# A change to a kernel

A Trainium2 kernel in raw Bass. Each change is traced through the code before it is run; then its result is given, and at the end why.

## The inputs

From the reference program:

~~~python
kernel_name = 'mk_flamingo_gated_d2_seqx_r4_a4b20e'
~~~

The reference program's inputs, by name, type and shape:

~~~text
x: float32 [16, 256, 256]
ctx_1024: float32 [16, 256, 256]
itok_BxSx2_0_63: int32 [16, 256, 2]
mask_Bx1xSxS2_ik1: int32 [16, 1, 256, 256]
g_xattn: float32 [2]
g_ffn: float32 [2]
L0_xattn_Wq: float32 [256, 256]
L0_xattn_bq: float32 [256]
L0_xattn_Wk: float32 [256, 256]
L0_xattn_bk: float32 [256]
L0_xattn_Wv: float32 [256, 256]
L0_xattn_bv: float32 [256]
L0_xattn_Wp: float32 [256, 256]
L0_xattn_bp: float32 [256]
L0_ffn_gate_w: float32 [8, 256]
L0_ffn_gate_bias: float32 [8]
L0_ffn_w1: float32 [8, 512, 256]
L0_ffn_w2: float32 [8, 256, 512]
L0_ffn_w3: float32 [8, 512, 256]
L0_ffn_sw1: float32 [512, 256]
L0_ffn_sw2: float32 [256, 512]
L0_ffn_sw3: float32 [512, 256]
L1_xattn_W_q: float32 [256, 1024]
L1_xattn_b_q: float32 [1024]
L1_xattn_W_k: float32 [256, 1024]
L1_xattn_b_k: float32 [1024]
L1_xattn_W_v: float32 [256, 1024]
L1_xattn_b_v: float32 [1024]
L1_xattn_W_o: float32 [1024, 256]
L1_xattn_b_o: float32 [256]
L1_ffn_clip_x: float32 [1]
L1_ffn_clip_down: float32 [1]
L1_ffn_w_gate: float32 [704, 256]
L1_ffn_w_up: float32 [704, 256]
L1_ffn_w_down: float32 [256, 704]
~~~

## The kernel

This version passes the check below. Parts that the changes do not touch are left out, as marked.

~~~python
import concourse.bass as bass
from concourse import mybir
from contextlib import ExitStack
import math
import numpy as np
F32 = mybir.dt.float32
F16 = mybir.dt.float16
BF16 = mybir.dt.bfloat16
I32 = mybir.dt.int32
U32 = mybir.dt.uint32
ACT = mybir.ActivationFunctionType
ALU = mybir.AluOpType
AX = mybir.AxisListType
B, S, D = 16, 256, 256
P = 128
TILES = B * S // P
KD = D // P
H = 16
EPS = 1e-5
ROUND = 1.5 * 2.0 ** 23
class Counter:
    def __init__(self, sem, per, start=1):
        self.sem, self.per, self.start = sem, per, start
    def wait(self, eng, b, k):
        eng.wait_ge(self.sem, b * self.per + k + self.start)
class Chain:
    def __init__(self, sem, per):
        self.sem, self.per = sem, per
    def begin(self, b):
        self.b, self.k = b, 0
    def link(self, eng, ins):
        self.k += 1
        ins.then_inc(self.sem, 1)
        eng.wait_ge(self.sem, self.b * self.per + self.k)
    def end(self):
        assert self.k == self.per, (self.k, self.per)
class Scope:
    taken = []
    def __init__(self, nc, ctx, tag):
        self.nc, self.ctx, self.tag = nc, ctx, tag
    def sb(self, name, shape, dt=F32):
        return self.ctx.enter_context(self.nc.sbuf_tensor(f"{self.tag}_{name}", shape, dt))
    def ps(self, name, shape, dt=F32):
        return self.ctx.enter_context(self.nc.psum_tensor(f"{self.tag}_{name}", shape, dt))
    def sem(self, name):
        sem = self.nc.alloc_semaphore(f"{self.tag}_{name}")
        Scope.taken.append(sem)
        return sem
    def counter(self, name, per, start=1):
        sig = Counter(self.sem(name), per, start)
        if start:
            self.nc.sync.sem_inc(sig.sem, start)
        return sig
    def chain(self, name, per):
        return Chain(self.sem(name), per)
def end_of_part(nc):
    nc.clear_and_free_semaphores(list(Scope.taken))
    Scope.taken.clear()
    nc.all_engine_barrier()
def three_products(nc, out, a_hi, a_lo, b_hi, b_lo, chunks):
    n = 0
    last = None
    for kt in range(chunks):
        for a, b in ((a_hi, b_hi), (a_hi, b_lo), (a_lo, b_hi)):
            last = nc.tensor.matmul(out, a(kt), b(kt), start=(n == 0), stop=(n == 3 * chunks - 1))
            n += 1
    return last
# ... lines 68 to 77 left out
    cs = s.sb("cs", [P, TILES, 2, 4])
# ... lines 79 to 116 left out
            def link(ins):
                ch.link(dve, ins)
# ... lines 119 to 151 left out
def tile_stats(nc, X, st, t):
    return nc.vector.bn_stats(st[:, bass.ds(t, 1), :].rearrange("p a s -> p (a s)"), X[:, bass.ds(t, 1), :].rearrange("p a d -> p (a d)"))
def layernorm_stats(nc, ctx, tag, X, st, mean, rstd, whole=False):
# ... lines 155 to 159 left out
    stats_done, steps, var_ready, root_ready = s.sem("stats_done"), s.sem("steps"), s.sem("var_ready"), s.sem("root_ready")
# ... lines 161 to 171 left out
            def link(ins):
                ch.link(dve, ins)
# ... lines 174 to 191 left out
def load_split(nc, ctx, tag, jobs, width, beside=None):
    s = Scope(nc, ctx, tag)
    NS = min(len(jobs), 4)
    stage = [s.sb(f"stage{i}", [P, width]) for i in range(NS)]
# ... lines 196 to 225 left out
        for plan in plans:
# ... lines 227 to 230 left out
    def run(steps_front, steps_back):
        for k in range(max(len(steps_front), len(steps_back))):
            if k < len(steps_front):
                steps_front[k]()
            if k < len(steps_back):
                steps_back[k]()
# ... lines 237 to 243 left out
def attention0(nc, ctx, X, mean, rstd, ctxT_d, w_d, bias_d, consts):
# ... lines 245 to 247 left out
    W = {n: (s.sb(f"w{n}h", [P, KD * D], F16), s.sb(f"w{n}l", [P, KD * D], F16)) for n in "qkvp"}
# ... lines 249 to 251 left out
    Wv = {n: tuple(t[:].rearrange("p (k n) -> p k n", k=KD) for t in W[n]) for n in "qkvp"}
    GW = 64
    MROW = 32
    PAIRS = H // 2
# ... lines 256 to 258 left out
    xh, xl = s.sb("xh", [P, KD, S], F16), s.sb("xl", [P, KD, S], F16)
# ... lines 260 to 276 left out
    pF = [s.ps(f"pF{i}", [P, 512]) for i in range(2)]
# ... lines 278 to 283 left out
    consts_in, cleared, keys_cleared = s.sem("consts_in"), s.sem("cleared"), s.sem("keys_cleared")
    ctx_in, ctx_hi, ctx_lo = s.counter("ctx_in", 16), s.counter("ctx_hi", 1), s.counter("ctx_lo", 1)
    xn_ready, x_hi, x_lo = s.counter("xn_ready", 1), s.counter("x_hi", 1), s.counter("x_lo", 1)
# ... lines 287 to 299 left out
    TURNS, AHEAD = 14, 7
    def front_order(steps, scores, last, ahead=[]):
# ... lines 302 to 306 left out
    with nc.Block() as block:
# ... lines 308 to 447 left out
            def front(b, par):
                def inputs():
                    f_full.wait(act, b, 1)
                    nc.scalar.activation(xh[:].rearrange("p k t -> p (k t)"), pF[0][:], ACT.Copy).then_inc(x_hi.sem, 1)
                def k_copies():
                    for q in range(4):
                        f_full.wait(act, b, 5 + q)
                        for h in range(2):
                            last = nc.scalar.activation(K32[par][h][64 * h:64 * h + 64, 2 * q:2 * q + 2, :].rearrange("p a t -> p (a t)"),
                                                        K_BANKS[q][64 * h:64 * h + 64, :], ACT.Copy)
                        last.then_inc(k32_ready.sem, 1)
                def q32_copies():
                    for q in range(4):
                        f_full.wait(act, b, 11 + q)
                        nc.scalar.activation(Q32[par][:, 2 * q:2 * q + 2, :].rearrange("p a t -> p (a t)"), Q32_BANKS[q],
                                             ACT.Copy).then_inc(q32_ready.sem, 1)
                return front_order([inputs, none, k_copies], None, q32_copies, ahead(b))
            def back(b, par):
                def exps(p2):
                    pv_full.wait(act, b, max(p2 // 2 - 1, 0))
                    for h in (2 * p2, 2 * p2 + 1):
                        t_full.wait(act, b, h + 1)
                        nc.scalar.activation(PT[h % 8][:], pT[h % 2][:], ACT.Exp, scale=float(dh) ** -0.5).then_inc(p_ready.sem, 1)
                def finish():
                    g_full.wait(act, b, 3)
                    nc.scalar.activation(oh[:].rearrange("p k t -> p (k t)"), pG[:], ACT.Copy).then_inc(o_hi.sem, 1)
                return back_order(exps, None, 0, [none, finish, none])
# ... lines 475 to 477 left out
        def _(dve):
# ... lines 479 to 495 left out
                def link(ins):
                    front_steps.link(dve, ins)
# ... lines 498 to 565 left out
            def back(b, par):
# ... lines 567 to 583 left out
                def residual():
# ... lines 585 to 590 left out
                    back_steps.end()
                return back_order(None, out, 0, [normalise, low, residual])
# ... lines 593 to 599 stand in the diff
    INNER = H * dh
    PAIRS = H // 2
# ... lines 602 to 621 stand in the diff
    bo = s.sb("bo", [P, D])
    ctxin = s.sb("ctxin", [P, KD, S])
    ch, cl = [s.sb(f"ch{i}", [P, KD, S], F16) for i in range(2)], [s.sb(f"cl{i}", [P, KD, S], F16) for i in range(2)]
    xn = s.sb("xn", [P, 2, D])
    xh, xl = s.sb("xh", [P, KD, S], F16), s.sb("xl", [P, KD, S], F16)
    maskin = s.sb("maskin", [P, 2, S], I32)
    maskq = [s.sb(f"maskq{i}", [P, 2, S], BF16) for i in range(2)]
    k32, q32 = [s.sb(f"k32{i}", [P, 2, S]) for i in range(2)], [s.sb(f"q32{i}", [P, 2, S]) for i in range(2)]
    QN, KN = [s.sb(f"QN{i}", [P, PAIRS, S], F16) for i in range(2)], [s.sb(f"KN{i}", [P, PAIRS, S], F16) for i in range(2)]
    VH, VL = [s.sb(f"VH{i}", [P, 2, INNER], F16) for i in range(2)], [s.sb(f"VL{i}", [P, 2, INNER], F16) for i in range(2)]
    NM, SM, RS = [s.sb(f"NM{i}", [P, 2]) for i in range(4)], [s.sb(f"SM{i}", [P, 2]) for i in range(4)], [s.sb(f"RS{i}", [P, 2]) for i in range(4)]
    P32 = [s.sb(f"P32{i}", [P, 2, S]) for i in range(4)]
# ... lines 634 to 649 stand in the diff
    v_hi, v_lo = s.counter("v_hi", 4), s.counter("v_lo", 4)
    s_full, s_max, e_ready, r_ready, n_ready = (s.counter(n, UNITS) for n in ("s_full", "s_max", "e_ready", "r_ready", "n_ready"))
    t_full, p_hi, p_lo = (s.counter(n, UNITS) for n in ("t_full", "p_hi", "p_lo"))
# ... lines 653 to 658 left out
    def plan(*parts):
        turns = {}
        for t, do in parts:
            turns.setdefault(t, []).append(do)
        return turns
    def run(turns, *plans):
        for t in range(turns):
            for p in plans:
                for do in p.get(t, []):
                    do()
    def later(p):
# ... lines 670 to 688 stand in the diff
            sp.dma_start(bqk[:, 0, :], bias_d["q"]).then_inc(consts_in, 16)
            sp.dma_start(bqk[:, 1, :], bias_d["k"]).then_inc(consts_in, 16)
            sp.dma_start(bvt[:], bias_d["v"]).then_inc(consts_in, 16)
            sp.dma_start(bo[:], bias_d["o"].partition_broadcast(P)).then_inc(consts_in, 16)
            src = ctxT_d.rearrange("(k p) t -> p k t", p=P)
            mq = mask_d.rearrange("(t p) k -> p t k", p=P)
            def stack(b, par):
                ctx_lo.wait(sp, b, 0)
                sp.dma_start(ctxin[:], src[:, :, bass.ts(b, S)]).then_inc(ctx_in.sem, 16)
# ... lines 698 to 707 left out
                for half in range(2):
                    qk_split.wait(sp, b, 4 + 2 * half + 2)
                    pr = slice(4 * half, 4 * half + 4)
                    for a in range(2):
                        r = slice(64 * a, 64 * a + 64)
                        sp.dma_start(QS[par][a][0:64, pr, :], QN[0][r, pr, :]).then_inc(stacked[half].sem, 16)
                        sp.dma_start(QS[par][a][64:P, pr, :], QN[1][r, pr, :]).then_inc(stacked[half].sem, 16)
            with sp.Fori(0, B // 2) as i:
                stack(i * 2, 0)
# ... lines 717 to 722 stand in the diff
                    nc.gpsimd.tensor_tensor(cl[par][:], ctxin[:], ch[par][:], ALU.subtract).then_inc(ctx_lo.sem, 1)
                def split(n):
                    q = n % 4
                    pr = slice(2 * q, 2 * q + 2)
                    dst, src, flat = ((KN, k32, k_flat), (QN, q32, q_flat))[n // 4]
# ... lines 728 to 730 left out
                    nc.gpsimd.tensor_copy(dst[0][:, pr, :], src[q % 2][:]).then_inc(qk_high.sem, 1)
                    qk_high.wait(pool, b, n + 1)
                    nc.gpsimd.tensor_tensor(dst[1][:, pr, :], src[q % 2][:], dst[0][:, pr, :], ALU.subtract).then_inc(qk_split.sem, 1)
                def make_mask():
# ... lines 735 to 737 left out
                    nc.gpsimd.tensor_scalar(maskq[par][:], maskin[:], 0.0, MASKED, ALU.is_equal, ALU.mult).then_inc(masks.sem, 1)
# ... lines 739 to 741 left out
            def back(b, par):
                def normalise(u):
                    r_ready.wait(pool, b, u + 1)
                    nc.gpsimd.nop(nofuse=True)
                    for a in range(2):
# ... lines 747 to 755 stand in the diff
                for v, w in ((bvh, 0), (bvh, 1), (bvl, 0)):
                    last = nc.tensor.matmul(pG[:, 0:D], v[:, p2:p2 + 1].broadcast_to([P, P]), Wv["o"][w][:, p2, :],
                                            start=(n == 0), stop=(n == 3 * PAIRS - 1))
                    n += 1
            last.then_inc(folds, 1)
# ... lines 761 to 775 stand in the diff
                def keys(q, a):
# ... lines 777 to 782 stand in the diff
                            k_flat.wait(pe, b, q - 1)
                    chunk(1 + q, Wv["k"], ch[par], cl[par], q, a)
# ... lines 785 to 791 left out
                def values(n, kt):
                    j, half = n // 2, n % 2
                    if kt == 0:
                        if n < 2:
                            q_flat.wait(pe, b, 3 + n)
                        else:
# ... lines 798 to 804 stand in the diff
                return plan((START, inputs), *[(KEYS[i], lambda i=i: keys(i // 2, i % 2)) for i in range(8)],
                            *[(QUERIES[i], lambda i=i: queries(i // 2, i % 2)) for i in range(8)],
                            *[(VALUES[i], lambda i=i: values(i // 2, i % 2)) for i in range(8)])
            def back(b, par):
# ... lines 809 to 842 left out
                def project(p2):
# ... lines 844 to 846 left out
                    for j in range(2):
                        ts = slice(j * P, (j + 1) * P)
# ... lines 849 to 851 left out
                    if p2 == PAIRS - 1:
                        last.then_inc(g_full.sem, 1)
                return plan(*[(u, lambda u=u: scores(u)) for u in range(UNITS)],
# ... lines 855 to 861 stand in the diff
            nc.scalar.activation(bvh[:], bvt[:], ACT.Copy).then_inc(folds, 1)
            nc.scalar.activation(bqk[:, 0, :], bqk[:, 0, :], ACT.Copy, scale=-float(dh) ** -0.5).then_inc(folds, 1)
            act.wait_ge(folds, 2)
            def front(b, par):
                def context_high():
                    ctx_in.wait(act, b, 16)
                    if not isinstance(b, int) or b > 1:
                        f_full.wait(act, b, -f_full.per)
# ... lines 870 to 882 stand in the diff
                    j, half = n // 2, n % 2
# ... lines 884 to 890 stand in the diff
                def exps(u):
                    s_max.wait(act, b, u + 1)
# ... lines 893 to 896 left out
                def high(u):
# ... lines 898 to 901 left out
                    nc.scalar.activation(PH[p2 % 2][:, :, :, j * P:(j + 1) * P].rearrange("p a k q -> p (a k) q"),
                                         pT[u % 2][:].rearrange("p a k q -> p (a k) q"), ACT.Copy).then_inc(p_hi.sem, 1)
                def out_high(p2):
                    pv_full.wait(act, b, p2 + 1)
                    nc.scalar.activation(oh[p2 % 2][:], pO[:], ACT.Copy, scale=1.0 / LIFT).then_inc(o_hi.sem, 1)
# ... lines 907 to 913 stand in the diff
            dve.wait_ge(folds, 2)
            nc.vector.tensor_tensor(bvl[:], bvt[:], bvh[:], ALU.subtract).then_inc(folded, 1)
# ... lines 916 to 921 stand in the diff
                        f_full.wait(dve, b, 1 - f_full.per)
# ... lines 923 to 946 stand in the diff
                def maxima(u):
                    s_full.wait(dve, b, u + 1)
                    if u == 0:
                        masks.wait(dve, b, 1)
                    t_full.wait(dve, b, u - 3) if u > 2 or not isinstance(b, int) or b else None
# ... lines 952 to 968 left out
                def finish():
                    g_full.wait(dve, b, 1)
                    nc.vector.tensor_tensor(proj[:], pG[:].rearrange("p (t d) -> p t d", t=2),
                                                                 bo[:].unsqueeze(1).broadcast_to([P, 2, D]), ALU.add).then_inc(g_out.sem, 1)
                    g_out.wait(dve, b, 1)
                    xb = X[:, bass.ds(2 * b, 2), :].rearrange("p t d -> p (t d)")
                    nc.vector.scalar_tensor_tensor(xb, proj[:].rearrange("p t d -> p (t d)"), gates[:, 1:2], xb, ALU.mult, ALU.add)\
                        .then_inc(x_done.sem, 1)
# ... lines 977 to 983 stand in the diff
SLOT_TILES = TOPK * TILES + NE
def moe_router(nc, ctx, X, mean, rstd, XT, gwh, gwl, rows_d, L, consts):
# ... lines 986 to 991 left out
    xt_full, xt_ready, l_full, l_out = s.counter("xt_full", 1), s.counter("xt_ready", 1), s.counter("l_full", 1), s.counter("l_out", 1)
# ... lines 993 to 1090 left out
    before, ones = s.sb("before", [P, P], BF16), s.sb("ones", [P, P], BF16)
# ... lines 1092 to 1134 left out
            def link(ins):
                ch.link(dve, ins)
# ... lines 1137 to 1197 left out
def slot_table(nc, ctx, slots_d, tok, POS, IDS, ident):
    s = Scope(nc, ctx, "st")
    NB = 4
    zero = s.sb("zero", [SLOT_TILES, P])
    back = s.sb("back", [SLOT_TILES, P])
    idx = [s.sb(f"idx{i}", [P, 1], U32) for i in range(NB)]
# ... lines 1204 to 1213 left out
    def on_pool(pool):
        nc.gpsimd.memset(zero[:], 0.0).then_inc(zero_ready, 1)
        pool.wait_ge(zeroed, 16)
        def scatter(i, first):
            for q in range(NB):
                k, half = q % TOPK, q // TOPK
# ... lines 1220 to 1238 left out
    def on_dve(dve):
        dve.wait_ge(ids_full, 1)
        nc.vector.tensor_copy(IDS[:], pI[:])
    return on_sync, on_pool, on_pe, on_dve
def steps_of(eng, n, step):
    step(0, 0, lambda d: d // 4, True, False)
    with eng.Fori(0, n // 4 - 1) as i:
        for u in range(1, 5):
# ... lines 1247 to 1253 stand in the diff
    hh, hl = s.sb("hh", [P, FK, P], F16), s.sb("hl", [P, FK, P], F16)
    pG, pU, pH = s.ps("pG", [P, F0]), s.ps("pU", [P, F0]), s.ps("pH", [P, FK * P])
# ... lines 1256 to 1260 left out
    if routed:
        IDS, ETAB, rows_d, y_d = routed
        idx = [s.sb(f"idx{i}", [P, 1], U32) for i in range(4)]
# ... lines 1264 to 1266 left out
        pX = s.ps("pX", [P, 2, KD, P], F16)
        idx_ready = s.counter("idx_ready", 1)
# ... lines 1269 to 1278 stand in the diff
                    nc.gpsimd.nop(nofuse=True)
                    nc.gpsimd.indirect_dma_start(out=xg[q][:].rearrange("p a d -> p (a d)"), out_offset=None, in_=rows_d,
                                                 in_offset=bass.IndirectOffsetOnAxis(ap=idx[q][:], axis=0))\
# ... lines 1282 to 1291 stand in the diff
                with sp.Fori(0, n // 4) as i:
                    for q in range(4):
                        st = i * 4 + q
                        y_out.wait(sp, st, 1)
                        sp.dma_start(yv[bass.ds(st, 1), :, :].rearrange("a p d -> (a p) d"), yb[q][:]).then_inc(stored[q].sem, 16)
# ... lines 1297 to 1306 left out
        def _(pe):
# ... lines 1308 to 1325 left out
            def step(st, q, turn, first, last_one):
                if routed:
# ... lines 1328 to 1332 left out
                    src = xt[q % 2]
# ... lines 1334 to 1354 left out
        def _(act):
            def step(st, q, turn, first, last_one):
                gate_full.wait(act, st, 1)
                h_ready.wait(act, st, 0)
# ... lines 1359 to 1365 stand in the diff
                xt_full.wait(dve, st, 1)
                nc.vector.tensor_copy(xt[q % 2][:], pX[:]).then_inc(xt_ready.sem, 1)
# ... lines 1368 to 1375 left out
            def step(st, q, turn, first, last_one):
                if routed:
                    if first:
                        xt_copy(0, 0)
                    if not last_one:
                        up_full.wait(dve, st, 0)
                        xt_copy(st + 1, q + 1)
                up_full.wait(dve, st, 1)
                silu_ready.wait(dve, st, 1)
                ht_full.wait(dve, st, 0)
                nc.vector.tensor_tensor(h[:], SG[:], pU[:], ALU.mult).then_inc(h_ready.sem, 1)
                if not first:
                    result(st - 1, (q - 1) % 4, turn(-1))
                hh_ready.wait(dve, st, 1)
                nc.vector.tensor_tensor(hl[:].rearrange("p k t -> p (k t)"), pH[:], hh[:].rearrange("p k t -> p (k t)"),
                                        ALU.subtract).then_inc(hl_ready.sem, 1)
                if last_one:
                    result(st, q, turn(0))
            steps_of(dve, n, step)
# ... lines 1395 to 1446 stand in the diff
    IDS = s.sb("IDS", [P, SLOT_TILES], U32)
    flat = "p k n -> p (k n)"
    with ExitStack() as c2:
        load_split(nc, c2, "wg", [(gw_d.rearrange("(k p) n -> p k n", p=P), gw[0][:].rearrange(flat), gw[1][:].rearrange(flat))], KD * NE)
    with ExitStack() as c2:
        jobs = [(w_d[n][e].rearrange("(k p) n -> p k n", p=P), W[n][0][:, e, :, :].rearrange(flat), W[n][1][:, e, :, :].rearrange(flat))
# ... lines 1453 to 1456 left out
    with ExitStack() as c2:
        moe_route(nc, c2, L, gb_d, consts[7], consts, tok, POS, GW, ETAB)
    with ExitStack() as c2:
# ... lines 1460 to 1466 stand in the diff
BLK = 512
QMAX = 127.0
# ... lines 1469 to 1577 left out
        col_ready, row_full, top_ready, all_full, st = (s.sem(f"{name}{x}") for x in ("col", "rowf", "topr", "allf", "st"))
# ... lines 1579 to 1583 left out
        def on_dve(dve, scale_done):
            ch = Chain(st, 0)
            ch.begin(0)
            dve.wait_ge(row_full, 1)
            nc.vector.reduce_max(top[:], pR[:], AX.X).then_inc(top_ready, 1)
            dve.wait_ge(all_full, 1)
            ch.link(dve, nc.vector.tensor_tensor(scale[:, which:which + 1], pB[:], sig[:, which:which + 1], ALU.mult))
            ch.link(dve, nc.vector.tensor_scalar(scale[:, which:which + 1], scale[:, which:which + 1], 1.0 / QMAX, None, ALU.mult))
            nc.vector.reciprocal(inv[:, which:which + 1], scale[:, which:which + 1]).then_inc(scale_done, 1)
# ... lines 1593 to 1601 left out
        q_ready, xt_full, xt_out = s2.counter("q_ready", 1), s2.counter("xt_full", 1), s2.counter("xt_out", 1)
        keep = s.ctx
        s.ctx = c2
        col_ready, scale_pe, scale_dve = scale_steps("a", 0, mcol[:])
        s.ctx = keep
# ... lines 1607 to 1685 left out
        scales, cleared = s2.sem("scales"), s2.sem("cleared")
# ... lines 1687 to 1741 left out
        hq_ready, y_full, scaled, added = s2.counter("hq_ready", 1), s2.counter("y_full", 2), s2.counter("scaled", 2), s2.counter("added", 2)
        stored = s2.sem("stored")
        keep = s.ctx
        s.ctx = c2
        col_ready, scale_pe, scale_dve = scale_steps("b", 1, hcol[:])
        s.ctx = keep
# ... lines 1748 to 1817 left out
def network(nc, out_d, scratch, x_d, ctxT_d, itok_d, mask_d, g_x_d, g_f_d, w0, b0, wm, gate_w_d, gate_b_d, w1, b1, wf, clip_d):
    with ExitStack() as ctx:
        s = Scope(nc, ctx, "g")
        X = s.sb("X", [P, TILES, D])
        consts = (s.sb("ident", [P, P]), s.sb("ident16", [P, P], F16), s.sb("identb", [P, P], BF16), s.sb("is0", [P, 1]),
                  s.sb("not0", [P, 1]), s.sb("cosT", [P, TILES, H]), s.sb("sinT", [P, TILES, H]), s.sb("gates", [P, 4]))
        POS, GW = s.sb("POS", [P, TOPK, TILES], U32), s.sb("GW", [P, TOPK, TILES])
        st, mean, rstd = s.sb("st", [P, TILES, 6]), s.sb("mean", [P, TILES]), s.sb("rstd", [P, TILES])
# ... lines 1826 to 1829 left out
        with ExitStack() as c2:
            attention0(nc, c2, X, mean, rstd, ctxT_d, w0, b0, consts)
        end_of_part(nc)
# ... lines 1833 to 1843 stand in the diff
            ffn1(nc, c2, X, mean, rstd, wf, clip_d, out_d, consts)
def kernel(**inputs):
# ... lines 1846 to 1849 left out
    def given(name, a):
        arrays[name] = np.ascontiguousarray(a)
        return nc.dram_tensor(name, arrays[name].shape, mybir.dt.from_np(arrays[name].dtype), kind="ExternalInput").ap()
# ... lines 1853 to 1861 left out
    wm = {}
    for n in ("w1", "w3", "w2"):
        routed = given(f"m{n}", v[f"L0_ffn_{n}"].transpose(0, 2, 1))
        shared = given(f"ms{n}", v[f"L0_ffn_s{n}"].T)
        wm[n] = [routed[e, :, :] for e in range(NE)] + [shared]
    gate_w, gate_b = given("gate_w", v["L0_ffn_gate_w"].T), given("gate_bias", v["L0_ffn_gate_bias"])
    w1 = {n: given(f"w1{n}", v[f"L1_xattn_W_{n}"]) for n in "qkvo"}
    b1 = {n: given(f"b1{n}", v[f"L1_xattn_b_{n}"].reshape(H // 2, P).T if n in "qkv" else v[f"L1_xattn_b_{n}"]) for n in "qkvo"}
    wf = {n[0]: given(f"wf{n}", v[f"L1_ffn_w_{n}"]) for n in ("gate", "up", "down")}
    clip = (given("clip_x", v["L1_ffn_clip_x"]), given("clip_down", v["L1_ffn_clip_down"]))
    scratch = (nc.dram_tensor("rows", [B * S, 2 * D], F16, kind="Internal").ap(),
               nc.dram_tensor("slots", [SLOT_TILES * P, 1], F32, kind="Internal").ap(),
               nc.dram_tensor("ys", [SLOT_TILES * P, D], F32, kind="Internal").ap())
# ... lines 1875 to 1878 left out
~~~

## The check

Each version is built for the chip and then run in the instruction-level simulator with its race detector on. The run must end, and the outputs must be finite and agree with the reference within bounds. A version can fail by a data race, a semaphore race, a deadlock, NaN or inf, wrong values, a read of memory that it has not written, or a refusal by the build. The simulator fills memory that was never written with NaN and refuses most reads of bytes that still belong to an earlier tile.

## Change 1, to the kernel above

~~~diff
--- before.py
+++ after.py
@@ -593,7 +593,7 @@
             normalised(0, True)
             pipeline(dve, front, back)
             x_done.wait(dve, B, 0)
-def attention1(nc, ctx, X, mean, rstd, ctxT_d, mask_d, w_d, bias_d, consts, combine):
+def attention1(nc, ctx, X, XW, ctxT_d, mask_d, bias_d, consts, POS, GW, y_d):
     ident, ident16, identb, is0, not0, cosT, sinT, gates = consts
     s = Scope(nc, ctx, "a1")
     dh = 64
@@ -602,20 +602,11 @@
     UNITS = 2 * PAIRS
     LIFT = 4096.0
     MASKED = 2.0 ** 40
-    W = {n: (s.sb(f"w{n}h", [P, KD * INNER], F16), s.sb(f"w{n}l", [P, KD * INNER], F16)) for n in "qkvo"}
     QS = [[s.sb(f"QS{i}{a}", [P, PAIRS, S], F16) for a in range(2)] for i in range(2)]
     KD2 = [[s.sb(f"KD{i}{a}", [P, PAIRS, S], F16) for a in range(2)] for i in range(2)]
     KZ = [[s.sb(f"KZ{i}{a}", [P, PAIRS, S], F16) for a in range(2)] for i in range(2)]
-    with ExitStack() as c2:
-        on_pool, add_share = moe_combine(nc, c2, X, *combine)
-        def on_dve(dve, n, jobs):
-            nc.vector.memset(KZ[n // 2][n % 2][64:P, :, :], 0.0)
-            add_share(dve, n, jobs)
-        beside = (on_pool, on_dve)
-        load_split(nc, c2, "w1", [(w_d[n].rearrange("(k p) n -> p k n", p=P), W[n][0][:], W[n][1][:]) for n in "qkvo"], KD * INNER, beside)
-    with ExitStack() as c2:
-        layernorm_stats(nc, c2, "l2", X, combine[0], mean, rstd)
-    Wv = {n: tuple(t[:].rearrange("p (k n) -> p k n", k=PAIRS if n == "o" else KD) for t in W[n]) for n in "qkvo"}
+    Wv = {n: tuple(XW[:, 2 * i + part, :].rearrange("p (k n) -> p k n", k=PAIRS if n == "o" else KD) for part in range(2))
+          for i, n in enumerate("qkvo")}
     bqk = s.sb("bqk", [P, 2, PAIRS])
     bvt = s.sb("bvt", [P, PAIRS])
     bvh, bvl = s.sb("bvh", [P, PAIRS], F16), s.sb("bvl", [P, PAIRS], F16)
@@ -634,16 +625,25 @@
     PH, PL = [s.sb(f"PH{i}", [P, 2, 2, S], F16) for i in range(2)], [s.sb(f"PL{i}", [P, 2, 2, S], F16) for i in range(2)]
     oh, ol = [s.sb(f"oh{i}", [P, S], F16) for i in range(2)], [s.sb(f"ol{i}", [P, S], F16) for i in range(2)]
     proj = s.sb("proj", [P, 2, D])
+    pick = [[s.sb(f"pick{i}{q}", [P, 1], U32) for q in range(2 * TOPK)] for i in range(2)]
+    routed = [[s.sb(f"routed{i}{q}", [P, D]) for q in range(2 * TOPK)] for i in range(2)]
+    bn = s.sb("bn", [P, 2, 6])
+    moments = [s.sb(f"moments{i}", [P, 2, 2]) for i in range(2)]
+    rstd = [s.sb(f"rstd{i}", [P, 2]) for i in range(2)]
+    var, root, corr = s.sb("var", [P, 2]), s.sb("root", [P, 2]), s.sb("corr", [P, 2])
     pF = [s.ps(f"pF{i}", [P, 512]) for i in range(2)]
     pS = [s.ps(f"pS{i}", [P, 2, S]) for i in range(2)]
     pT = [s.ps(f"pT{i}", [P, 2, 2, P]) for i in range(2)]
     pO = s.ps("pO", [P, S])
     pG = s.ps("pG", [P, 512])
-    consts_in, folded, folds = s.sem("consts_in"), s.sem("folded"), s.sem("folds")
+    consts_in, cleared, folded, folds = s.sem("consts_in"), s.sem("cleared"), s.sem("folded"), s.sem("folds")
     ctx_in, mask_in = s.counter("ctx_in", 16), s.counter("mask_in", 16)
     ctx_hi, ctx_lo, masks = s.counter("ctx_hi", 1), s.counter("ctx_lo", 1), s.counter("masks", 1)
     xn_ready, x_hi, x_lo = s.counter("xn_ready", 1), s.counter("x_hi", 1), s.counter("x_lo", 1)
     f_full = s.counter("f_full", 13)
+    pick_ready, gathered = s.counter("pick_ready", 4), [s.counter(f"gathered{i}", 64, start=0) for i in range(2)]
+    combined, var_ready, root_ready = s.counter("combined", 1), s.counter("var_ready", 1), s.counter("root_ready", 1)
+    comb_steps = s.chain("comb_steps", 7)
     k_flat, q_flat = s.counter("k_flat", 4), s.counter("q_flat", 4)
     qk_high, qk_split = s.counter("qk_high", 8), s.counter("qk_split", 8)
     stacked = [s.counter(f"stacked{half}", 160) for half in range(2)]
@@ -670,19 +670,25 @@
         return {t - UNITS: p[t] for t in p if t >= UNITS}
     def now(p):
         return {t: p[t] for t in p if t < UNITS}
-    def batches(eng, front, back):
-        def step(new, old, soon):
+    def batches(eng, comb, front, back):
+        def step(new, old, *soon):
             (new_low, new_first), (old_low, old_first) = new, old
             run(UNITS, later(old_low), now(new_low), now(new_first), later(old_first), *soon)
         idle = ({}, {})
-        run(UNITS, now(front(0, 0)))
-        step(back(0, 0), idle, (later(front(0, 0)), now(front(1, 1))))
-        with eng.Fori(0, B // 2 - 1) as i:
-            b = i * 2
-            step(back(b + 1, 1), back(b, 0), (later(front(b + 1, 1)), now(front(b + 2, 0))))
-            step(back(b + 2, 0), back(b + 1, 1), (later(front(b + 2, 0)), now(front(b + 3, 1))))
-        step(back(B - 1, 1), back(B - 2, 0), (later(front(B - 1, 1)),))
-        step(idle, back(B - 1, 1), ())
+        run(UNITS, comb(0, 0, 0))
+        run(UNITS, now(front(0, 0)), comb(1, 1, 0))
+        step(back(0, 0), idle, later(front(0, 0)), now(front(1, 1)), comb(2, 0, 1))
+        with eng.Fori(0, B // 2 - 2) as i:
+            b = i * 2 + 1
+            step(back(b, 1), back(b - 1, 0), later(front(b, 1)), now(front(b + 1, 0)), comb(b + 2, 1, i + 1))
+            step(back(b + 1, 0), back(b, 1), later(front(b + 1, 0)), now(front(b + 2, 1)), comb(b + 3, 0, i + 2))
+        step(back(B - 3, 1), back(B - 4, 0), later(front(B - 3, 1)), now(front(B - 2, 0)), comb(B - 1, 1, B // 2 - 1))
+        step(back(B - 2, 0), back(B - 3, 1), later(front(B - 2, 0)), now(front(B - 1, 1)))
+        step(back(B - 1, 1), back(B - 2, 0), later(front(B - 1, 1)))
+        step(idle, back(B - 1, 1))
+    def uncombined(b, par, turn):
+        return {}
+    GATHER, ADD, ROOT, REFINE = 8, 12, 13, 15
     with nc.Block() as block:
         @block.sync
         def _(sp):
@@ -717,6 +723,25 @@
                 stack(i * 2 + 1, 1)
         @block.gpsimd
         def _(pool):
+            for z in (z for zs in KZ for z in zs):
+                nc.gpsimd.memset(z[64:P, :, :], 0.0).then_inc(cleared, 1)
+            pool.wait_ge(cleared, 4)
+            def comb(b, par, turn):
+                def gathers():
+                    if not isinstance(b, int) or b > 1:
+                        combined.wait(pool, b, -1)
+                    for q in range(2 * TOPK):
+                        nc.gpsimd.tensor_copy(pick[par][q][:], POS[:, q % TOPK, bass.ds(2 * b + q // TOPK, 1)]).then_inc(pick_ready.sem, 1)
+                    pick_ready.wait(pool, b, 4)
+                    nc.gpsimd.nop(nofuse=True)
+                    for q in range(2 * TOPK):
+                        nc.gpsimd.indirect_dma_start(out=routed[par][q][:], out_offset=None, in_=y_d,
+                                                     in_offset=bass.IndirectOffsetOnAxis(ap=pick[par][q][:], axis=0)).then_inc(gathered[par].sem, 16)
+                def inverse_root():
+                    var_ready.wait(pool, b, 1)
+                    nc.gpsimd.nop(nofuse=True)
+                    nc.gpsimd.tensor_scalar(root[:], var[:], -0.5, None, ALU.pow).then_inc(root_ready.sem, 1)
+                return plan((GATHER, gathers), (ROOT, inverse_root))
             def front(b, par):
                 def context_low():
                     ctx_hi.wait(pool, b, 1)
@@ -747,9 +772,10 @@
                         last = nc.gpsimd.tensor_scalar(P32[u % 4][:, a, :], P32[u % 4][:, a, :], RS[u % 4][:, a:a + 1], LIFT, ALU.mult, ALU.mult)
                     last.then_inc(n_ready.sem, 1)
                 return plan(*[(u + LAG_R, lambda u=u: normalise(u)) for u in range(UNITS)]), {}
-            batches(pool, front, back)
+            batches(pool, comb, front, back)
         @block.tensor
         def _(pe):
+            pe.wait_ge(cleared, 4)
             pe.wait_ge(folded, 1)
             n = 0
             for p2 in range(PAIRS):
@@ -761,15 +787,16 @@
             def front(b, par):
                 def inputs():
                     xn_ready.wait(pe, b, 1)
-                    v_lo.wait(pe, b, 0)
+                    if not isinstance(b, int) or b:
+                        v_lo.wait(pe, b, -1)
                     for kt in range(KD):
                         for j in range(2):
-                            last = nc.tensor.transpose(pF[0][:, kt * S + j * P:kt * S + (j + 1) * P],
+                            last = nc.tensor.transpose(pF[par][:, kt * S + j * P:kt * S + (j + 1) * P],
                                                        xn[:, j, kt * P:(kt + 1) * P], ident[:])
                     last.then_inc(f_full.sem, 1)
                 def chunk(job, wt, ah, al, q, a):
                     m = slice((2 * q + a) * P, (2 * q + a + 1) * P)
-                    last = three_products(nc, pF[job % 2][:, a * S:(a + 1) * S], lambda kt: wt[0][:, kt, m], lambda kt: wt[1][:, kt, m],
+                    last = three_products(nc, pF[(job + par) % 2][:, a * S:(a + 1) * S], lambda kt: wt[0][:, kt, m], lambda kt: wt[1][:, kt, m],
                                           lambda kt: ah[:, kt, :], lambda kt: al[:, kt, :], KD)
                     if a == 1:
                         last.then_inc(f_full.sem, 1)
@@ -777,6 +804,7 @@
                     if a == 0:
                         if q == 0:
                             ctx_lo.wait(pe, b, 1)
+                            v_lo.wait(pe, b, 0)
                         elif q == 1:
                             x_lo.wait(pe, b, 1)
                         else:
@@ -798,7 +826,7 @@
                             v_lo.wait(pe, b, n - 1)
                     ts, cs = slice(j * P, (j + 1) * P), slice(half * 512, half * 512 + 512)
                     for i, (c, w) in enumerate(((ch, 0), (ch, 1), (cl, 0))):
-                        last = nc.tensor.matmul(pF[(9 + n) % 2][:], c[par][:, kt, ts], Wv["v"][w][:, kt, cs],
+                        last = nc.tensor.matmul(pF[(9 + n + par) % 2][:], c[par][:, kt, ts], Wv["v"][w][:, kt, cs],
                                                 start=(kt == 0 and i == 0), stop=(kt == 1 and i == 2))
                     if kt == 1:
                         last.then_inc(f_full.sem, 1)
@@ -855,7 +883,7 @@
                             *[(u + LAG_T, lambda u=u: transposes(u)) for u in range(UNITS)],
                             *[(2 * p2 + LAG_PV, lambda p2=p2: pv(p2)) for p2 in range(PAIRS)],
                             *[(2 * p2 + LAG_OUT, lambda p2=p2: project(p2)) for p2 in range(PAIRS)]), {}
-            batches(pe, front, back)
+            batches(pe, uncombined, front, back)
         @block.scalar
         def _(act):
             act.wait_ge(consts_in, 64)
@@ -870,13 +898,13 @@
                     nc.scalar.activation(ch[par][:], ctxin[:], ACT.Copy).then_inc(ctx_hi.sem, 1)
                 def inputs():
                     f_full.wait(act, b, 1)
-                    nc.scalar.activation(xh[:].rearrange("p k t -> p (k t)"), pF[0][:], ACT.Copy).then_inc(x_hi.sem, 1)
+                    nc.scalar.activation(xh[:].rearrange("p k t -> p (k t)"), pF[par][:], ACT.Copy).then_inc(x_hi.sem, 1)
                 def queries(q):
                     f_full.wait(act, b, 6 + q)
                     qk_split.wait(act, b, 3 + q if q > 1 else 0) if q > 1 or not isinstance(b, int) or b else None
                     for a in range(2):
                         p2 = 2 * q + a
-                        last = nc.scalar.activation(q32[q % 2][:, a, :], pF[(5 + q) % 2][:, a * S:(a + 1) * S], ACT.Identity,
+                        last = nc.scalar.activation(q32[q % 2][:, a, :], pF[(5 + q + par) % 2][:, a * S:(a + 1) * S], ACT.Identity,
                                                     bias=bqk[:, 0, p2:p2 + 1], scale=-float(dh) ** -0.5)
                     last.then_inc(q_flat.sem, 1)
                 def values(n):
@@ -884,7 +912,7 @@
                     f_full.wait(act, b, 10 + n)
                     if n == 0 and (not isinstance(b, int) or b > 1):
                         pv_full.wait(act, b, -PAIRS)
-                    nc.scalar.activation(VH[par][:, j, half * 512:half * 512 + 512], pF[(9 + n) % 2][:], ACT.Copy).then_inc(v_hi.sem, 1)
+                    nc.scalar.activation(VH[par][:, j, half * 512:half * 512 + 512], pF[(9 + n + par) % 2][:], ACT.Copy).then_inc(v_hi.sem, 1)
                 return plan((0, context_high), (START, inputs), *[(QUERIES[2 * q + 1], lambda q=q: queries(q)) for q in range(4)],
                             *[(VALUES[2 * q + 1], lambda q=q: values(q)) for q in range(4)])
             def back(b, par):
@@ -907,7 +935,7 @@
                 return (plan(*[(u + LAG_T, lambda u=u: high(u)) for u in range(UNITS)],
                              *[(2 * p2 + LAG_PV, lambda p2=p2: out_high(p2)) for p2 in range(PAIRS)]),
                         plan(*[(u, lambda u=u: exps(u)) for u in range(UNITS)]))
-            batches(act, front, back)
+            batches(act, uncombined, front, back)
         @block.vector
         def _(dve):
             dve.wait_ge(consts_in, 64)
@@ -916,6 +944,35 @@
             dve.wait_ge(folds, 3)
             nc.vector.tensor_tensor(bo[:], bo[:], pG[:, 0:D], ALU.add).then_inc(folded, 1)
             dve.wait_ge(folded, 2)
+            def comb(b, par, turn):
+                def link(ins):
+                    comb_steps.link(dve, ins)
+                def add():
+                    comb_steps.begin(b)
+                    gathered[par].wait(dve, turn, 64)
+                    for k in range(TOPK):
+                        for j in range(2):
+                            x = X[:, bass.ds(2 * b + j, 1), :].rearrange("p a d -> p (a d)")
+                            last = nc.vector.scalar_tensor_tensor(x, routed[par][TOPK * j + k][:], GW[:, k, bass.ds(2 * b + j, 1)], x, ALU.mult, ALU.add)
+                        link(last)
+                    nc.vector.nop(nofuse=True)
+                    for j in range(2):
+                        last = nc.vector.bn_stats(bn[:, j, :], X[:, bass.ds(2 * b + j, 1), :].rearrange("p a d -> p (a d)"))
+                    last.then_inc(combined.sem, 1)
+                    combined.wait(dve, b, 1)
+                    nc.vector.nop(nofuse=True)
+                    for j in range(2):
+                        last = nc.vector.bn_aggr(moments[par][:, j, :], bn[:, j, :])
+                    link(last)
+                    nc.vector.tensor_scalar(var[:], moments[par][:, :, 1], EPS, None, ALU.add).then_inc(var_ready.sem, 1)
+                def finish():
+                    root_ready.wait(dve, b, 1)
+                    link(nc.vector.tensor_tensor(corr[:], root[:], root[:], ALU.mult))
+                    link(nc.vector.tensor_tensor(corr[:], corr[:], var[:], ALU.mult))
+                    link(nc.vector.tensor_scalar(corr[:], corr[:], -0.5, 1.5, ALU.mult, ALU.add))
+                    link(nc.vector.tensor_tensor(rstd[par][:], root[:], corr[:], ALU.mult))
+                    comb_steps.end()
+                return plan((ADD, add), (REFINE, finish))
             def front(b, par):
                 def normalised():
                     if not isinstance(b, int) or b:
@@ -923,24 +980,24 @@
                     for j in range(2):
                         t = 2 * b + j
                         last = nc.vector.tensor_scalar(xn[:, j, :], X[:, bass.ds(t, 1), :].rearrange("p a d -> p (a d)"),
-                                                       mean[:, bass.ds(t, 1)], rstd[:, bass.ds(t, 1)], ALU.subtract, ALU.mult)
+                                                       moments[par][:, j, 0:1], rstd[par][:, j:j + 1], ALU.subtract, ALU.mult)
                     last.then_inc(xn_ready.sem, 1)
                 def inputs():
                     x_hi.wait(dve, b, 1)
-                    nc.vector.tensor_tensor(xl[:].rearrange("p k t -> p (k t)"), pF[0][:], xh[:].rearrange("p k t -> p (k t)"),
+                    nc.vector.tensor_tensor(xl[:].rearrange("p k t -> p (k t)"), pF[par][:], xh[:].rearrange("p k t -> p (k t)"),
                                             ALU.subtract).then_inc(x_lo.sem, 1)
                 def keys(q):
                     f_full.wait(dve, b, 2 + q)
                     qk_split.wait(dve, b, q - 1 if q > 1 else -4) if q > 1 or not isinstance(b, int) or b else None
                     for a in range(2):
                         p2 = 2 * q + a
-                        last = nc.vector.tensor_scalar(k32[q % 2][:, a, :], pF[(1 + q) % 2][:, a * S:(a + 1) * S], bqk[:, 1, p2:p2 + 1], None, ALU.add)
+                        last = nc.vector.tensor_scalar(k32[q % 2][:, a, :], pF[(1 + q + par) % 2][:, a * S:(a + 1) * S], bqk[:, 1, p2:p2 + 1], None, ALU.add)
                     last.then_inc(k_flat.sem, 1)
                 def values(n):
                     j, half = n // 2, n % 2
                     cs = slice(half * 512, half * 512 + 512)
                     v_hi.wait(dve, b, n + 1)
-                    nc.vector.tensor_tensor(VL[par][:, j, cs], pF[(9 + n) % 2][:], VH[par][:, j, cs], ALU.subtract).then_inc(v_lo.sem, 1)
+                    nc.vector.tensor_tensor(VL[par][:, j, cs], pF[(9 + n + par) % 2][:], VH[par][:, j, cs], ALU.subtract).then_inc(v_lo.sem, 1)
                 return plan((0, normalised), (START, inputs), *[(KEYS[2 * q + 1], lambda q=q: keys(q)) for q in range(4)],
                             *[(VALUES[2 * q + 1], lambda q=q: values(q)) for q in range(4)])
             def back(b, par):
@@ -977,7 +1034,7 @@
                 return {}, plan(*[(u, lambda u=u: maxima(u)) for u in range(UNITS)], *[(u + LAG_R, lambda u=u: inverse(u)) for u in range(UNITS)],
                             *[(u + LAG_T, lambda u=u: low(u)) for u in range(UNITS)],
                             *[(2 * p2 + LAG_PV, lambda p2=p2: out_low(p2)) for p2 in range(PAIRS)], (END, finish))
-            batches(dve, front, back)
+            batches(dve, comb, front, back)
             x_done.wait(dve, B, 0)
 NE, TOPK, F0 = 8, 2, 512
 FK = F0 // P
@@ -1247,7 +1304,7 @@
             step(i * 4 + u, u % 4, lambda d: i + (u + d) // 4, False, False)
     for st in range(n - 3, n):
         step(st, st % 4, lambda d: (st + d) // 4, False, st == n - 1)
-def mlp_phase(nc, ctx, tag, n, X, XT, W1, W3, W2, consts, routed, beside=None):
+def mlp_phase(nc, ctx, tag, n, X, XT, W1, W3, W2, consts, routed, beside=None, ahead=None):
     ident, ident16, gates = consts[0], consts[1], consts[7]
     s = Scope(nc, ctx, tag)
     SG, h = s.sb("SG", [P, F0]), s.sb("h", [P, F0])
@@ -1269,10 +1326,26 @@
         gathered = [s.counter(f"gathered{i}", 16, start=0) for i in range(4)]
         stored = [s.counter(f"stored{i}", 16) for i in range(4)]
         xt_full, xt_ready = s.counter("xt_full", 1), s.counter("xt_ready", 1)
+    if ahead:
+        XW, next_w_d = ahead
+        stage = [s.sb(f"stage{i}", [P, KD * F0]) for i in range(2)]
+        staged = [s.sem(f"staged{i}") for i in range(2)]
+        next_hi, next_lo = s.sem("next_hi"), s.sem("next_lo")
+        AHEAD = 8
+        SPANS = [(1 + 2 * j, min(3 + 2 * j, n // 4)) for j in range(AHEAD + 1)]
+        def columns(j, part):
+            return XW[:, 2 * (j // 2) + part, (j % 2) * KD * F0:(j % 2 + 1) * KD * F0]
+        def next_load(eng, j):
+            src = next_w_d["qkvo"[j // 2]].rearrange("(k p) n -> p k n", p=P)
+            k = src.shape[1] // 2
+            eng.dma_start(stage[j % 2][:].rearrange("p (k n) -> p k n", k=k), src[:, (j % 2) * k:(j % 2 + 1) * k, :]).then_inc(staged[j % 2], 16)
     with nc.Block() as block:
         if routed:
             @block.gpsimd
             def _(pool):
+                def next_low(j):
+                    pool.wait_ge(next_hi, j + 1)
+                    nc.gpsimd.tensor_tensor(columns(j, 1), stage[j % 2][:], columns(j, 0), ALU.subtract).then_inc(next_lo, 1)
                 def gather(st, q):
                     nc.gpsimd.tensor_copy(idx[q][:], IDS[:, bass.ds(st, 1)]).then_inc(idx_ready.sem, 1)
                     idx_ready.wait(pool, st, 1)
@@ -1282,10 +1355,13 @@
                         .then_inc(gathered[q].sem, 16)
                 for q in range(4):
                     gather(q, q)
-                with pool.Fori(1, n // 4) as i:
-                    for q in range(4):
-                        xt_full.wait(pool, i * 4, q - 3)
-                        gather(i * 4 + q, q)
+                for j, (i0, i1) in enumerate(SPANS):
+                    with pool.Fori(i0, i1) as i:
+                        for q in range(4):
+                            xt_full.wait(pool, i * 4, q - 3)
+                            gather(i * 4 + q, q)
+                    if j < AHEAD:
+                        next_low(j)
             @block.sync
             def _(sp):
                 yv = y_d.rearrange("(s p) d -> s p d", p=P)
@@ -1359,7 +1435,26 @@
                 nc.scalar.activation(SG[:], pG[:], ACT.Silu).then_inc(silu_ready.sem, 1)
                 ht_full.wait(act, st, 1)
                 nc.scalar.activation(hh[:].rearrange("p k t -> p (k t)"), pH[:], ACT.Copy).then_inc(hh_ready.sem, 1)
-            steps_of(act, n, step)
+            def next_high(j):
+                if j >= 1 and j + 1 < AHEAD:
+                    act.wait_ge(next_lo, j)
+                    next_load(nc.scalar, j + 1)
+                act.wait_ge(staged[j % 2], 16 * (j // 2 + 1))
+                nc.scalar.activation(columns(j, 0), stage[j % 2][:], ACT.Copy).then_inc(next_hi, 1)
+            if ahead:
+                next_load(nc.scalar, 0)
+                next_load(nc.scalar, 1)
+                step(0, 0, lambda d: d // 4, True, False)
+                for j, (i0, i1) in enumerate(SPANS):
+                    with act.Fori(i0 - 1, i1 - 1) as i:
+                        for u in range(1, 5):
+                            step(i * 4 + u, u % 4, lambda d: i + (u + d) // 4, False, False)
+                    if j < AHEAD:
+                        next_high(j)
+                for st in range(n - 3, n):
+                    step(st, st % 4, lambda d: (st + d) // 4, False, st == n - 1)
+            else:
+                steps_of(act, n, step)
         @block.vector
         def _(dve):
             def xt_copy(st, q):
@@ -1395,52 +1490,13 @@
             if beside:
                 beside[3](dve)
             y_out.wait(dve, n, 0)
-def moe_combine(nc, ctx, X, st, POS, GW, y_d):
-    s = Scope(nc, ctx, "mc")
-    NB = 8
-    ROUNDS = TILES * TOPK // NB
-    idx = [[s.sb(f"idx{u}{i}", [P, 1], U32) for i in range(NB)] for u in range(2)]
-    y = [[s.sb(f"y{u}{i}", [P, D]) for i in range(NB)] for u in range(2)]
-    idx_ready = s.sem("idx_ready")
-    gathered = [[s.counter(f"gathered{u}{i}", 16, start=0) for i in range(NB)] for u in range(2)]
-    added = s.counter("added", NB)
-    def on_pool(pool):
-        def gathers(i, u, first):
-            if not first:
-                added.wait(pool, i, -NB)
-            for q in range(NB):
-                nc.gpsimd.tensor_copy(idx[u][q][:], POS[:, q % TOPK, bass.ds(i * (NB // TOPK) + q // TOPK, 1)]).then_inc(idx_ready, 1)
-            pool.wait_ge(idx_ready, (i + 1) * NB)
-            nc.gpsimd.nop(nofuse=True)
-            for q in range(NB):
-                nc.gpsimd.indirect_dma_start(out=y[u][q][:], out_offset=None, in_=y_d,
-                                             in_offset=bass.IndirectOffsetOnAxis(ap=idx[u][q][:], axis=0)).then_inc(gathered[u][q].sem, 16)
-        gathers(0, 0, True)
-        gathers(1, 1, True)
-        with pool.Fori(1, ROUNDS // 2) as j:
-            for u in range(2):
-                gathers(j * 2 + u, u, False)
-    def on_dve(dve, part, parts):
-        with dve.Fori(ROUNDS // 2 * part // parts, ROUNDS // 2 * (part + 1) // parts) as j:
-            for u in range(2):
-                i = j * 2 + u
-                for q in range(NB):
-                    t = i * (NB // TOPK) + q // TOPK
-                    x = X[:, bass.ds(t, 1), :].rearrange("p a d -> p (a d)")
-                    gathered[u][q].wait(dve, j, 16)
-                    added.wait(dve, i, q)
-                    nc.vector.scalar_tensor_tensor(x, y[u][q][:], GW[:, q % TOPK, bass.ds(t, 1)], x, ALU.mult, ALU.add).then_inc(added.sem, 1)
-                    if q % TOPK == TOPK - 1:
-                        added.wait(dve, i, q + 1)
-                        tile_stats(nc, X, st, t)
-    return on_pool, on_dve
-def moe(nc, ctx, X, mean, rstd, w_d, gw_d, gb_d, consts, scratch, POS, GW):
+def moe(nc, ctx, X, XW, mean, rstd, w_d, gw_d, gb_d, next_w_d, consts, scratch, POS, GW):
     rows_d, slots_d, y_d = scratch
     s = Scope(nc, ctx, "mo")
     W = {n: tuple(s.sb(f"{n}{part}", [P, NE + 1, FK if n == "w2" else KD, D if n == "w2" else F0], F16) for part in "hl")
          for n in ("w1", "w3", "w2")}
     gw = [s.sb(f"gw{part}", [P, KD, NE], F16) for part in "hl"]
-    XT = s.sb("XT", [P, 2, KD, TILES * P], F16)
+    XT = XW[:].rearrange("p (s k h) n -> p s k (h n)", s=2, k=KD)
     L = s.sb("L", [P, TILES, NE])
     tok = s.sb("tok", [P, TILES])
     ETAB = s.sb("ETAB", [1, SLOT_TILES], I32)
@@ -1460,7 +1516,7 @@
         table = slot_table(nc, c2, slots_d, tok, POS, IDS, consts[0])
         mlp_phase(nc, c2, "ms", TILES, X, XT, W["w1"], W["w3"], W["w2"], consts, None, table)
     with ExitStack() as c2:
-        mlp_phase(nc, c2, "me", SLOT_TILES, X, XT, W["w1"], W["w3"], W["w2"], consts, (IDS, ETAB, rows_d, y_d))
+        mlp_phase(nc, c2, "me", SLOT_TILES, X, XT, W["w1"], W["w3"], W["w2"], consts, (IDS, ETAB, rows_d, y_d), None, (XW, next_w_d))
 I1 = 704
 IT = -(-I1 // P)
 LASTROWS = I1 - (IT - 1) * P
@@ -1833,11 +1889,13 @@
         with ExitStack() as c2:
             layernorm_stats(nc, c2, "l1", X, st, mean, rstd, whole=True)
         with ExitStack() as c2:
-            moe(nc, c2, X, mean, rstd, wm, gate_w_d, gate_b_d, consts, scratch, POS, GW)
-        end_of_part(nc)
-        with ExitStack() as c2:
-            attention1(nc, c2, X, mean, rstd, ctxT_d, mask_d, w1, b1, consts, (st, POS, GW, scratch[2]))
-        end_of_part(nc)
+            XW = Scope(nc, c2, "xw").sb("XW", [P, 8, TILES * P // 2], F16)
+            with ExitStack() as c3:
+                moe(nc, c3, X, XW, mean, rstd, wm, gate_w_d, gate_b_d, w1, consts, scratch, POS, GW)
+            end_of_part(nc)
+            with ExitStack() as c3:
+                attention1(nc, c3, X, XW, ctxT_d, mask_d, b1, consts, POS, GW, scratch[2])
+            end_of_part(nc)
         with ExitStack() as c2:
             layernorm_stats(nc, c2, "l3", X, st, mean, rstd, whole=True)
         with ExitStack() as c2:
~~~

### Trace

1. Hunks in order.
- attention1 header: loses `mean, rstd, w_d, combine`, gains `XW, POS, GW, y_d`. `W`, `moe_combine`, `load_split` and `layernorm_stats` go; `Wv` becomes views of `XW`.
- New SBUF: `pick`, `routed`, `bn`, `moments`, `rstd`, `var`, `root`, `corr`. New semaphores: `cleared`, `pick_ready`, `gathered`, `combined`, `var_ready`, `root_ready`, `comb_steps`.
- `batches` gets `comb`, which runs one batch ahead.
- Pool: memsets of `KZ`, gathers, `inverse_root`. PE: `cleared` wait, job banks shifted by `par`, `v_lo` waits split. ACT and DVE: the same bank shift; DVE gets `add` and `finish`.
- mlp_phase: `ahead`, with `stage`, `staged`, `next_hi`, `next_lo`, split loops on Pool and ACT.
- moe: `XT` is a view of `XW`. network: `XW` spans both parts.

2. Are the `XW` shapes right? `XW` is [128, 8, 2048] F16. "p (s k h) n" with s=2, k=2 gives h=2, so XT is [128,2,2,4096] as before. `columns(j, part)` is row 2*(j//2)+part, half j%2, 1024 elements. For q, src is [128,2,1024], half k=1, so 1024; for o, [128,8,256], half k=4, so 1024. j=0..7 and two parts fill all 16 half rows. `Wv` reads row 2*i+part with k=2 (or 8 for o), the same order.

3. Does writing `XW` destroy an `XT` still read? The writes sit in "me", whose operand is `src = xt[q % 2]`, filled from `xg`. "ms" is an earlier Block. Blocks already order unsignalled work in the old code: `nc.vector.tensor_copy(IDS[:], pI[:])` has no increment, yet the next Block reads IDS. That also covers the last `next_low(7)`, whose `next_lo` increment nobody waits for.

4. Stage reuse. Loads 0 and 1 go out first. `next_high(j)` for 1≤j≤6 waits `next_lo >= j`, so `next_low(j-1)` has read stage[(j-1)%2], and load j+1 uses that stage. `next_low(j-1)` itself waited `next_hi >= j`, so ACT's read is done too. `staged[j % 2]` wants 16*(j//2+1): 16,16,32,32,...,64,64. One load per semaphore is in flight, so only the full count meets the wait.

5. Loop cover and deadlock in "me". n = 2*32+8 = 72, n//4 = 18. SPANS: (1,3),(3,5),...,(15,17),(17,18). Pool covers 1..17; ACT covers 0..16, steps 1..68, then 69, 70, 71. After span j Pool has gathered tiles to 8j+11, while ACT reaches `next_high(j)` after step 8j+8. Could ACT need a tile Pool has not gathered? Step 8j+8 plus the one-ahead copy needs 8j+9, below 8j+11. Pool's last gather in the span needs `xt_full` of tile 8j+7, which precedes ACT's stop. `next_high(j)` wants `next_lo` j, from after Pool's span j-1. No cycle.

6. Space in "me", in bytes: globals 39448 (X 32768, cos/sin 4096, the rest small), XW 32768, W 110592, gw/L/tok/ETAB/IDS about 1792, SG and h 4096, hh and hl 2048, stage 8192: 198936. Hidden buffers inferred from use: xg 4096, xt 2048, yb 4096; with the printed idx 16: 209192 against about 208 KiB. It fits by about 3.5 KiB on these shapes; lines 1264 to 1266 are left out, so xg, yb and xt rest on inference.

7. Space in attention1: 39448+32768+49152 (QS, KD2, KZ)+1152+2048+4096+2048+2048+2048+2048+8192+16384+16384+96+8192+8192+2048+2048 = 198392, and 8344 new = 206736. Padding small tensors to 32 bytes adds about 1.5 KiB. Below about 208 KiB. PSUM stays at 2+2+2+1+1 = 8 banks.

8. Do the `KZ` zeros arrive? Pool memsets four upper halves, each incrementing `cleared`; PE starts with `pe.wait_ge(cleared, 4)`. The lower halves are other partitions.

9. Batch calls: comb 0; front 0 with comb 1; back 0 with front 1 and comb 2; the loop i=0..5 gives comb 2i+3 (turn i+1) and 2i+4 (turn i+2), so 3..14; then comb(15,1,7). Backs run 1..12 in the loop, then 13, 14, 15. Each b appears once, turn = b//2, and comb(b) precedes front(b)'s `normalised` by one run.

10. Gathers. `combined.wait(pool, b, -1)` wants value b, that is b-1 combs done, so comb b-2, last user of routed[par] and pick[par], is finished. `pick_ready` wants 4b+5 with start 1: four copies per comb. `gathered[par]` wants 64*turn+64, all four DMAs, and the next four are issued only after `combined`. Could a mix of DMAs satisfy it early? The full sum is demanded and no later DMA overlaps. Index q maps to (k=q%2, j=q//2); DVE reads `routed[par][TOPK * j + k]` with GW[:, k, 2b+j]: agrees.

11. Chain: two adds, one bn_aggr, four in `finish` make 7, matching the assert. Only the second of each pair increments. The Trainium skill's PSUM page calls VectorE's queue strict FIFO; its VectorE page warns that the drain does not make a same-engine read-after-write safe without a semaphore. Here each dependent group waits on the later instruction of the pair. With j=0 and j=1 touching different tiles, no dependent read precedes a wait.

12. `var` is rewritten only after DVE's earlier `finish`, which waited `root_ready`, so Pool has read it. `root` is rewritten after `var_ready` of the next comb, itself after the last `link` that read `root`. `moments[par]` and `rstd[par]` were last read by normalised(b-2), earlier on DVE; x_hi(b-2) has since been waited for. The Newton step root*(1.5-0.5*root²*var) is right. Pool's `pow` runs SBUF to SBUF; the Trainium skill does not say which ALU operations it accepts.

13. Turn edges: gather at Pool 8, add at DVE 12, root at Pool 13, finish at DVE 15. All point forward. START, KEYS and the lags are left out.

14. Banks. 13 jobs per batch is odd, so adding `par` makes bank = (13b+job)%2. Job 0 of b uses par, last held by job 11 of b-1, values n=2. `v_lo.wait(pe, b, -1)` wants 4b, start 1, so 4b-1 done: n=2 consumed. Job 1 uses 1-par, last job 12; `v_lo.wait(pe, b, 0)` wants 4b+1: all four. Job 2 waits `x_lo`. For b=0 the first wait is skipped and the second is met by the start value. ACT and DVE readers have matching indices: (5+q+par), (1+q+par), (9+n+par).

15. Did the weaker job 0 wait cover `xh`/`xl`? ACT overwrites `xh` after f_full(b,1), posted by PE after every b-1 matmul that reads `xh` or `xl`, since matmuls complete in order; DVE writes `xl` after `x_hi`.

16. No fault is found. The riskiest new access is job 0's transpose into pF[par] while values n=3 are still being evacuated; it is closed by `v_lo.wait(pe, b, -1)` and the opposite bank. Remaining doubt lies in space in "me" and hidden turn constants. The forecast is a pass.

Verdict before the run: it passes the check (chance of passing: 83 in 100).

### Result

The version was refused by the build.

~~~text
AssertionError: tensor_scalar on nc.gpsimd: op0=pow and op1=bypass must each be one of bypass, add, subtract, mult, max, min, is_equal, is_gt, is_ge, is_le, is_lt, the Pool engine's TENSOR_SCALAR op set (neuron-cc: NCC_IXCG966 "Instruction engine check failed (Pool)"; a bit-vector op pair is a Vector-engine-only form there, NCC_IBIR766). not_equal and the bit-vector ops run on nc.vector.tensor_scalar; divide, pow, mod and abs_max on neither engine's tensor_scalar
  line 775, in _: batches(pool, comb, front, back)
  line 678, in batches: run(UNITS, comb(0, 0, 0))
  line 668, in run: do()
  line 743, in inverse_root: nc.gpsimd.tensor_scalar(root[:], var[:], -0.5, None, ALU.pow).then_inc(root_ready.sem, 1)
~~~

## Trying a fix

The message refuses `nc.gpsimd.tensor_scalar(root[:], var[:], -0.5, None, ALU.pow)`, at line 743 in `inverse_root`: `op0=pow` is outside the Pool engine's set, and the message adds that neither engine's `tensor_scalar` takes `pow`. The change set this off by adding that line. The build reaches it through line 775 and `comb(0, 0, 0)` at line 678, in the first run of turns. The other printed Pool `tensor_scalar` calls use `is_equal` and `mult`. Moving the line to DVE would be refused too. A repair must put 1/sqrt(var) into `root` between `var_ready` and the Newton step. A ScalarE `Sqrt` at turn `ROOT` and a VectorE `reciprocal` in `finish` supply it; the Trainium skill's ScalarE page recommends `Sqrt` but warns about `Rsqrt`. The reciprocal adds a link, so the chain counts 8.

~~~diff
--- before.py
+++ after.py
@@ -644,5 +644,5 @@
     pick_ready, gathered = s.counter("pick_ready", 4), [s.counter(f"gathered{i}", 64, start=0) for i in range(2)]
     combined, var_ready, root_ready = s.counter("combined", 1), s.counter("var_ready", 1), s.counter("root_ready", 1)
-    comb_steps = s.chain("comb_steps", 7)
+    comb_steps = s.chain("comb_steps", 8)
     k_flat, q_flat = s.counter("k_flat", 4), s.counter("q_flat", 4)
     qk_high, qk_split = s.counter("qk_high", 8), s.counter("qk_split", 8)
@@ -738,9 +738,5 @@
                         nc.gpsimd.indirect_dma_start(out=routed[par][q][:], out_offset=None, in_=y_d,
                                                      in_offset=bass.IndirectOffsetOnAxis(ap=pick[par][q][:], axis=0)).then_inc(gathered[par].sem, 16)
-                def inverse_root():
-                    var_ready.wait(pool, b, 1)
-                    nc.gpsimd.nop(nofuse=True)
-                    nc.gpsimd.tensor_scalar(root[:], var[:], -0.5, None, ALU.pow).then_inc(root_ready.sem, 1)
-                return plan((GATHER, gathers), (ROOT, inverse_root))
+                return plan((GATHER, gathers))
             def front(b, par):
                 def context_low():
@@ -936,5 +932,10 @@
                              *[(2 * p2 + LAG_PV, lambda p2=p2: out_high(p2)) for p2 in range(PAIRS)]),
                         plan(*[(u, lambda u=u: exps(u)) for u in range(UNITS)]))
-            batches(act, uncombined, front, back)
+            def comb(b, par, turn):
+                def square_root():
+                    var_ready.wait(act, b, 1)
+                    nc.scalar.activation(root[:], var[:], ACT.Sqrt).then_inc(root_ready.sem, 1)
+                return plan((ROOT, square_root))
+            batches(act, comb, front, back)
         @block.vector
         def _(dve):
@@ -968,4 +969,5 @@
                 def finish():
                     root_ready.wait(dve, b, 1)
+                    link(nc.vector.reciprocal(root[:], root[:]))
                     link(nc.vector.tensor_tensor(corr[:], root[:], root[:], ALU.mult))
                     link(nc.vector.tensor_tensor(corr[:], corr[:], var[:], ALU.mult))
~~~

No printed `pow` is left. ACT waits at turn 13 for what DVE posts at turn 12, and DVE waits for ACT at turn 15, so the order stays forward. ACT overwrites `root` only after the next `var_ready`, behind the linked reads. The chain is 2+1+5 = 8, and no memory is added. The in-place reciprocal is elementwise. Risk remains in faults the refusal hid: the space in "me", the left-out lags and ordering elsewhere in this large change. Chance of passing: 77 in 100.

The patched version passed the check.

The run confirms that the build accepts the new form and that the check ends clean; the patched version was not run on a chip. The patch cures the fault for the check: `root` still gets the inverse root, now through `Sqrt` and `reciprocal`. It gives up running this step on Pool: the ACT queue now waits for `var_ready` in every batch, and DVE has one more link. No other printed line uses `ALU.pow`.

## Why change 1 failed

The rule that decides is the Pool engine's op set for `tensor_scalar`, which the builder asserts when the instruction is built, whatever the operands are. It comes from the message. Before the change no printed Pool instruction computed a root: attention1 took `mean` and `rstd` from `layernorm_stats`, whose own root is in left-out lines.

On a chip. The build refuses this version, so no program exists and nothing reaches a chip.

The trace in hindsight. Step 12 went wrong at "Pool's `pow` runs SBUF to SBUF". The step saw the deciding operation, checked only the memory that it touches, and took the open question of the op as harmless. Step 16 then named space and turn constants as the remaining doubt and left this out.

The printed code gave a warning. In the printed lines `ALU.pow` appears only in the new line, so nothing shown of the passing kernel vouched for it. It should have been carried forward as the riskiest new operation. The op set itself is a builder rule that had to be known.

Recounted, the byte total 206736, the spans up to (17,18), the seven chain links of the failing version and the bank parity hold on the printed lines; the patched version has eight links. The total 209192 adds up, but its shares for `xg`, `xt` and `yb` are inferred from use. Step 7's padding of about 1.5 KiB is too high: rounding the small tensors up to 32 bytes adds 784 bytes, which does not change its conclusion.

To carry over. When a change puts an ALU operation on an engine's instruction where the passing code is not seen to use it, check the operation against that engine's op set for that very instruction; `pow` is refused in `tensor_scalar` on Pool whatever memory it touches, and by the message VectorE's `tensor_scalar` does not take it either.
